# A change to a kernel

A Trainium2 kernel in raw Bass for eight cores. Each change is traced through the code before it is run; then its result is given, and at the end why.

## The inputs

From the reference program:

~~~python
kernel_name = 'mk_seq_preln_d1_jaxref_r8_187753'
_drawn_inputs = setup_inputs
def setup_inputs(seed: int=0):
    np.random.seed(seed)
    _w = jnp.asarray
    def _L0_attn_setup():
        import jax, jax.numpy as jnp
        import numpy as np
        N, L, D_IN, H, HD, D_OUT = (4, 256, 128, 16, 64, 128)
        DIM = H * HD
        key = jax.random.key(seed)
        ks = jax.random.split(key, 5)
        s_in = 1.0 / np.sqrt(D_IN)
        s_d = 1.0 / np.sqrt(DIM)
        return {'data': jax.random.normal(ks[0], (N, L, D_IN), jnp.float32), 'W_qkv': jax.random.uniform(ks[1], (D_IN, 3 * DIM), jnp.float32, -s_in, s_in), 'b_qkv': jax.random.uniform(ks[2], (3 * DIM,), jnp.float32, -s_in, s_in), 'W_out': jax.random.uniform(ks[3], (DIM, D_OUT), jnp.float32, -s_d, s_d), 'b_out': jax.random.uniform(ks[4], (D_OUT,), jnp.float32, -s_d, s_d)}
    _L0_attn_in = _L0_attn_setup()
    def _L0_ffn_setup():
        import jax, jax.numpy as jnp
        import numpy as np
        E = 8
        H = 128
        M = 256
        K = 2
        SE = 1
        BSZ, SEQ = (2, 128)
        W_SCALE = 0.02
        key = jax.random.key(seed)
        ks = jax.random.split(key, 9)
        return {'x': jax.random.normal(ks[0], (BSZ, SEQ, H), jnp.float32), 'gate_w': jax.random.normal(ks[1], (E, H), jnp.float32) * W_SCALE, 'beta': jnp.zeros((E,), jnp.float32), 'gate_proj_w': jax.random.normal(ks[2], (E, H, M), jnp.float32) * W_SCALE, 'up_proj_w': jax.random.normal(ks[3], (E, H, M), jnp.float32) * W_SCALE, 'down_proj_w': jax.random.normal(ks[4], (E, M, H), jnp.float32) * W_SCALE, 'shared_gate_w': jax.random.normal(ks[5], (SE, H, M), jnp.float32) * W_SCALE, 'shared_up_w': jax.random.normal(ks[6], (SE, H, M), jnp.float32) * W_SCALE, 'shared_down_w': jax.random.normal(ks[7], (SE, M, H), jnp.float32) * W_SCALE}
    _L0_ffn_in = _L0_ffn_setup()
    _d = {'L0_attn_data': _L0_attn_in['data'], 'L0_attn_W_qkv': _L0_attn_in['W_qkv'], 'L0_attn_b_qkv': _L0_attn_in['b_qkv'], 'L0_attn_W_out': _L0_attn_in['W_out'], 'L0_attn_b_out': _L0_attn_in['b_out'], 'L0_ffn_gate_w': _L0_ffn_in['gate_w'], 'L0_ffn_beta': _L0_ffn_in['beta'], 'L0_ffn_gate_proj_w': _L0_ffn_in['gate_proj_w'], 'L0_ffn_up_proj_w': _L0_ffn_in['up_proj_w'], 'L0_ffn_down_proj_w': _L0_ffn_in['down_proj_w'], 'L0_ffn_shared_gate_w': _L0_ffn_in['shared_gate_w'], 'L0_ffn_shared_up_w': _L0_ffn_in['shared_up_w'], 'L0_ffn_shared_down_w': _L0_ffn_in['shared_down_w']}
    _x0 = _d['L0_attn_data']
    _d['L0_attn_data'] = jax.random.normal(jax.random.fold_in(jax.random.key(seed), 1), (8, 512, 128), dtype=_x0.dtype)
    del _x0
    return _d
def setup_inputs(seed=0):
    import zlib
    import numpy as np
    out = dict(_drawn_inputs(seed))
    spreads = {'L0_ffn_beta': (0.0, 0.8)}
    factors = {'L0_attn_W_qkv': 3.154,
     'L0_attn_b_out': 3.063,
     'L0_ffn_gate_w': 8.0,
     'L0_ffn_gate_proj_w': 8.0,
     'L0_ffn_up_proj_w': 8.0,
     'L0_ffn_down_proj_w': 8.0,
     'L0_ffn_shared_gate_w': 6.906,
     'L0_ffn_shared_up_w': 6.82,
     'L0_ffn_shared_down_w': 6.831}
    for name, (base, spread) in spreads.items():
        noise = np.random.default_rng([zlib.crc32(name.encode()), seed]).standard_normal(out[name].shape)
        drawn = base * np.exp(spread * noise) if base else spread * noise
        out[name] = jnp.asarray(drawn.astype(out[name].dtype))
    for name, factor in factors.items():
        out[name] = (out[name] * factor).astype(out[name].dtype)
    return out
~~~

## The kernel

This version passes the check below. Parts that the changes do not touch are left out, as marked.

~~~python
from contextlib import ExitStack
import numpy as np
import concourse.bacc as bacc
import concourse.mybir as mybir
from concourse.bass_utils import run_bass_kernel_spmd
F32, F32R, F16, U32 = mybir.dt.float32, mybir.dt.float32r, mybir.dt.float16, mybir.dt.uint32
ALU, ACT, AX = mybir.AluOpType, mybir.ActivationFunctionType, mybir.AxisListType
NCORES = 8
P = 128
L = 512
D = 128
HD = 64
NPAIR = 8
DIM = 2 * HD * NPAIR
KT = L // P
NE, M = 8, 256
MT = M // P
NEXP = NE + 1
WE = 2 * M + MT * D
# ... lines 20 to 24 left out
def build_program():
# ... lines 26 to 29 left out
    xt_in = given("xt", (D, L))
    wqk_in = given("wqk", (D, NPAIR, 2, P))
    wv_in = given("wv", (D, DIM))
    wo_in = given("wo", (P, NPAIR, D))
    bias_in = given("bias", (P, 3 * NPAIR + 1))
    gate_in = given("gate", (P, 2 * NE))
    exp_in = given("experts", (NEXP, P, WE))
    out_t = nc.dram_tensor("out_t", (D, L), F32, kind="ExternalOutput").ap()
    ctx = ExitStack()
    with ctx:
# ... lines 40 to 45 left out
        def bank(name, cols=512):
            return ctx.enter_context(nc.psum_tensor(name, [P, cols], F32))
        def wait(eng, s, n):
            if n > 0:
                eng.wait_ge(s, n)
        xn = sb("xn", [P, KT, D], F32)
        xT = sb("xT", [P, 2, L], F32R)
        xT_hi, xT_lo = xT[:, 0], xT[:, 1]
        yT = sb("yT", [P, L], F32)
        raw = sb("raw", [P, 2 * DIM + DIM + NPAIR * D], F32)
        raw_qk = raw[:, 0:2 * DIM].rearrange("p (r s d) -> p r s d", r=NPAIR, s=2)
        raw_v = raw[:, 2 * DIM:3 * DIM]
        raw_wo = raw[:, 3 * DIM:].rearrange("p (r d) -> p r d", r=NPAIR)
        raw_exp = [raw[:, i * WE:(i + 1) * WE] for i in range(RAW_SLOTS)]
        wqk = sb("wqk_s", [P, NPAIR, 2, 2, P], F32R)
        wv = sb("wv_s", [P, 2, DIM], F32R)
        wo = sb("wo_s", [P, NPAIR, 2, D], F32R)
        w_exp = sb("w_exp", [P, NEXP, 2, WE], F32R)
        qk = sb("qk", [P, 2, 2, 4, L], F32R)
# ... lines 65 to 70 stand in the diff
        k_first, q_second, k_second = e32[:, 1, 0:L], e32[:, 0, 0:L], e32[:, 0, L:]
        o_sb = sb("o_sb", [P, KT, P], F32)
        m_row = sb("m_row", [2 * KT, P], F32R)
        mx = sb("mx", [P, 2, KT], F32)
        ones_first = w_exp[:, NEXP - 1, 0, 0:P]
        m_first = w_exp[:, NEXP - 1, 0, P:P + L]
        rec = sb("rec", [P, KT], F32)
        ident = sb("ident", [P, P], F32)
        bias = sb("bias_s", [P, 3 * NPAIR + 1], F32)
# ... lines 80 to 90 left out
        both = sb("both", [P, KT, 2, NE], F32)
# ... lines 92 to 98 left out
        hf = prob32[:, 0:4 * L].rearrange("p (b m q) -> p b m q", b=2, m=MT)
        cb = prob32[:, 4 * L:6 * L].rearrange("p (b q) -> p b q", b=2)
        o_out = prob32[:, 6 * L:7 * L]
        cT = nat[:, 0, 0]
        sel = nat[:, 0, 1:3].rearrange("r j (e m) -> r (j e) m", m=P)
        o_chan = raw[:, (RAW_SLOTS - 1) * WE:(RAW_SLOTS - 1) * WE + L]
        qk_pair, ox_pair = bank("qk_bank", 2 * L), bank("ox_bank", 2 * L)
        qv_bank, k_bank = qk_pair[:, 0:L], qk_pair[:, L:]
        o_bank, x_bank = ox_pair[:, 0:L], ox_pair[:, L:]
        s_bank = [bank(f"scores{i}", 2 * L) for i in range(2)]
        quarter = [b[:, s * L:(s + 1) * L] for b in s_bank for s in range(2)]
        H = L // 2
# ... lines 111 to 116 stand in the diff
        s_cst, s_oz, s_sel, s_eps, s_stat, s_mv, s_lv, s_rstd, s_xn = sems("identity o_zeros selectors eps stats mean_var log_var rstd normalised")
        s_tr, s_xh, s_xl, s_x2 = sems("x_transposed x_hi x_lo residual_by_tokens")
        s_whi, s_wsp = sems("w_hi w_split")
        s_v, s_vh, s_vl, s_ones, s_k2 = sems("v_done v_hi v_lo v_ones k2_ones")
        s_q, s_k, s_kf, s_ot, s_y, s_mt = sems("q_done k_done first_copies ot_done y_done mt_done")
        s_mm, s_sm, s_pv, s_exp = sems("max_mm scores_done pv_done exp_done")
        s_qh, s_kh, s_oh, s_mr = sems("q_hi k_hi o_hi mrow")
        s_ql, s_kl, s_ol, s_mx, s_on, s_rec, s_ya, s_pl, s_pd = sems("q_lo k_lo o_lo maxed o_norm o_rec y_acc p_lo p_lo_vector")
# ... lines 125 to 128 left out
        s_eh, s_el, s_ev = sems("expert_hi expert_lo expert_lo_vector")
# ... lines 130 to 139 left out
        def split3(pe, out_ap, sta_hi, sta_lo, mov_hi, mov_lo, start=True, stop=True):
            pe.matmul(out_ap, sta_hi, mov_hi, start=start, stop=False)
            pe.matmul(out_ap, sta_hi, mov_lo, start=False, stop=False)
            return pe.matmul(out_ap, sta_lo, mov_hi, start=False, stop=stop)
        x2_bank = (qv_bank, x_bank)
        xT_bank = (o_bank, quarter[1], quarter[1], o_bank)
        def ln_tiles(g):
            for i in range(HT):
                t = (g % 2) * HT + i
# ... lines 149 to 152 left out
        def ln_aggr(dve, g):
            dve.wait_ge(s_stat, HT * (g + 1))
            for t, _ in ln_tiles(g):
                dve.bn_aggr(mv[:, t, :], stats[:, t, :]).then_inc(s_mv, 1)
        def ln_rstd(act, g):
            ts = slice((g % 2) * HT, (g % 2 + 1) * HT)
            act.wait_ge(s_mv, HT * (g + 1))
            act.activation(logvar[:, ts], mv[:, ts, 1], ACT.Ln, bias=eps[:, 0:1]).then_inc(s_lv, 1)
            act.wait_ge(s_lv, g + 1)
            act.activation(rstd[:, ts], logvar[:, ts], ACT.Exp, scale=-0.5).then_inc(s_rstd, 1)
        def ln_norm(dve, g):
            dve.wait_ge(s_rstd, g + 1)
            for t, src in ln_tiles(g):
                dve.tensor_scalar(xn[:, t, :], src, mv[:, t, 0:1], rstd[:, t:t + 1],
                                  ALU.subtract, ALU.mult).then_inc(s_xn, 1)
        def ln_transpose(pe, g):
            for i, (t, _) in enumerate(ln_tiles(g)):
                pe.wait_ge(s_xn, HT * g + i + 1)
                last = pe.transpose(xT_bank[g][:, i * P:(i + 1) * P], xn[:, t, :], ident[:, :])
            last.then_inc(s_tr, 1)
# ... lines 173 to 175 left out
        def xT_low(dve, g):
            dve.wait_ge(s_xh, g + 1)
            dve.tensor_tensor(xT_lo[:, HALF[g % 2]], xT_bank[g][:, 0:H],
                              xT_hi[:, HALF[g % 2]].bitcast(F32), ALU.subtract).then_inc(s_xl, 1)
        FIRST, SECOND = 2, 4
        w_parts = [(wqk[:, 0, :, 0, :], wqk[:, 0, :, 1, :], raw_qk[:, 0]),
# ... lines 182 to 185 left out
                   (wo[:, :, 0, :], wo[:, :, 1, :], raw_wo)]
        def weight_hi(act, n):
            hi, _, src = w_parts[n]
            act.wait_ge(s_wr[n], 16)
            act.activation(hi, src, ACT.Copy).then_inc(s_whi, 1)
        def weight_lo(eng, n):
            hi, lo, src = w_parts[n]
            eng.wait_ge(s_whi, n + 1)
            eng.tensor_tensor(lo, src, hi.bitcast(F32), ALU.subtract).then_inc(s_wsp, 1)
        def expert_hi(act, n):
            act.wait_ge(s_er[n % RAW_SLOTS], 16 * (n // RAW_SLOTS + 1))
            act.activation(w_exp[:, n, 0], raw_exp[n % RAW_SLOTS], ACT.Copy).then_inc(s_eh, 1)
        def expert_lo(eng, n, part=slice(0, WE)):
            eng.wait_ge(s_eh, n + 1)
            return eng.tensor_tensor(w_exp[:, n, 1, part], raw_exp[n % RAW_SLOTS][:, part],
                                     w_exp[:, n, 0, part].bitcast(F32), ALU.subtract)
        def load_expert(sp, n):
            if n < RAW_SLOTS:
                sp.wait_ge(s_wsp, 4 if n == 0 else len(w_parts))
            else:
                sp.wait_ge(s_el, n - RAW_SLOTS + 1)
            sp.dma_start(raw_exp[n % RAW_SLOTS], exp_in[n]).then_inc(s_er[n % RAW_SLOTS], 16)
        VCHUNKS, VH, VT = 8, 4, 2
        def v_chunk(i):
# ... lines 210 to 216 stand in the diff
            hs, ts = v_chunk(i)
            return v_hl[:, ts, hs, (slice(0, HD), slice(HD + 1, VD))[part]]
        def max_pair(u, j):
            if u == 0:
                return s_bank[j % 2]
            return (ox_pair, qk_pair)[j % 2]
        def mt_at(u, h=0):
            if u == 0:
                return (o_bank[0:1, :], x_bank[0:HD + 1, :])[h]
            return k_bank[0:2 * KT, 0:P]
# ... lines 227 to 234 left out
        tail_o_bank = (o_bank, k_bank, o_bank, quarter[2])
        tail_ot_bank = (quarter[0], k_bank)
# ... lines 237 to 239 left out
        def qk_bank(u, s):
            return (o_bank, x_bank)[s] if u == 1 else (qv_bank, k_bank)[s]
        def pe_qk(pe, u):
            pe.wait_ge(s_wsp, u + 1 if u < FIRST else 4 if u < SECOND else 5)
            for s in range(2):
                w = wqk[:, u, s]
                if s == 1 and u > 1:
                    pe.wait_ge(s_mr, u + 1)
                split3(pe, qk_bank(u, s), w[:, 0], w[:, 1], xT_hi, xT_lo).then_inc((s_q, s_k)[s], 1)
        def pe_v(pe, i):
            hs, ts = v_chunk(i)
            cols = slice(hs.start * HD, hs.stop * HD)
            for j in range(VT):
                t = slice((ts.start + j) * P, (ts.start + j + 1) * P)
                last = split3(pe, v_bank(i)[:, j * VH * HD:(j + 1) * VH * HD], xT_hi[:, t], xT_lo[:, t],
                              wv[:, 0, cols], wv[:, 1, cols])
            last.then_inc(s_v, 1)
        def pe_max_first(pe, h, j):
            hs = slice(h * HD, (h + 1) * HD)
            for i in range(2):
                t = 2 * j + i
                pe.matmul(s_bank[j][:, i * L:(i + 1) * L], nat[hs, 0, 0, t * P:(t + 1) * P], nat[hs, 0, 2, :],
                          start=True, stop=True).then_inc(s_mm, 1)
        def pe_max(pe, u, j):
            for h in range(2):
                hs = slice(h * HD, (h + 1) * HD)
                pe.matmul(max_pair(u, j)[:, h * L:(h + 1) * L], nat[hs, u % 2, 0, j * P:(j + 1) * P], nat[hs, u % 2, 2, :],
                          start=True, stop=True).then_inc(s_mm, 1)
        def pe_mt_first(pe, h):
            for t in range(KT):
                last = pe.transpose(mt_at(0, h)[:, t * P:(t + 1) * P], o_sb[:, t, 0:(1, HD + 1)[h]], ident[:, :])
            last.then_inc(s_mt, 1)
        def pe_mt(pe, u):
            pe.wait_ge(s_mx, 4 * u + 4)
            pe.transpose(mt_at(u), mx[:, :, :], ident[:, :]).then_inc(s_mt, 1)
        def pe_scores_first(pe, i):
            h, half = piece(i)
            hs = slice(h * HD, (h + 1) * HD)
            dst = [s_bank[i % 2][:, j * L:(j + 1) * L] for j in range(2)]
            wait(pe, s_exp, i - 1)
            for j in range(2):
                ts = slice((2 * half + j) * P, (2 * half + j + 1) * P)
                split3(pe, dst[j], nat[hs, 0, 2, ts], nat[hs, 0, 3, ts], nat[hs, 0, 0, :], nat[hs, 0, 1, :], stop=False)
            pe.wait_ge(s_mr, h + 1)
            for j in range(2):
                last = pe.matmul(dst[j], ones_first[hs, :], m_first[hs, :], start=False, stop=True)
            last.then_inc(s_sm, 1)
        def pe_scores(pe, u, i):
            h, half = piece(i)
            wait(pe, s_exp, 4 * u + i - 1)
            pe.wait_ge(s_put[h][u % 2], put_count(u))
            pe.wait_ge(s_mp[h], 16 * u)
            R = HD + 1
            tiles, qs = (range(HT * half, HT * (half + 1)), slice(0, L)) if u < LAST else (range(KT), HALF[half])
            for at, t in enumerate(tiles):
                ts = slice(t * P, (t + 1) * P)
                n = qs.stop - qs.start
                dst = s_bank[i % 2][:, at * n:(at + 1) * n]
                pe.matmul(dst, k1[:, u % 2, h, ts], q1[:, u % 2, h, qs], start=True, stop=False)
                last = pe.matmul(dst, k2[0:R, u % 2, h, ts], q2[0:R, u % 2, h, qs], start=False, stop=True)
            last.then_inc(s_sm, 1)
        def pe_pv(pe, u, h, qs, bank=o_bank, first=0):
            for q in qs:
                dst = bank[:, (q - first) * (HD + 1):(q - first + 1) * (HD + 1)]
                for t in range(KT):
                    hi = prob[:, 0, h, t, q * P:(q + 1) * P]
                    lo = prob[:, 1, h, t, q * P:(q + 1) * P]
                    v = v_hl[:, t, 2 * u + h, :]
                    pe.matmul(dst, hi, v[:, 0:HD + 1], start=(t == 0), stop=False)
                    pe.matmul(dst[:, 0:HD], hi, v[:, HD + 1:], start=False, stop=False)
                    last = pe.matmul(dst, lo, v[:, 0:HD + 1], start=False, stop=(t == KT - 1))
            return last
        def pe_pv_first(pe, u, h):
            for i in range(2):
                wait_low(pe, 4 * u + 2 * h + i)
            if h == 0:
                pe.wait_ge(s_vl, 2 * (u // 2) + 2)
# ... lines 317 to 323 stand in the diff
                last = pe.transpose(ot_bank(u)[:, t * P:(t + 1) * P], o_sb[:, t, :], ident[:, :])
# ... lines 325 to 332 stand in the diff
            pe.wait_ge(s_qh, 1)
            pe.wait_ge(s_kh, 1)
            pe_max_first(pe, 0, 0)
            pe_max_first(pe, 0, 1)
            pe.wait_ge(s_wsp, 3)
            pe.wait_ge(s_ql, 1)
            pe_v(pe, 0)
            pe.wait_ge(s_mx, 1)
            pe_max_first(pe, 1, 0)
            pe.wait_ge(s_kf, 1)
            pe_v(pe, 1)
            pe.wait_ge(s_mx, 2)
# ... lines 345 to 347 left out
            pe.wait_ge(s_mx, 3)
            pe.wait_ge(s_kl, 1)
            pe.wait_ge(s_of, 3)
            pe_scores_first(pe, 0)
            pe.wait_ge(s_mx, 4)
# ... lines 353 to 355 left out
            pe.wait_ge(s_qh, 2)
            pe.wait_ge(s_kh, 2)
            pe.wait_ge(s_mr, 2)
            pe_max(pe, 1, 0)
            pe_scores_first(pe, 2)
            pe.wait_ge(s_vl, 2)
            pe_max(pe, 1, 1)
            pe.wait_ge(s_mx, 5)
            pe_max(pe, 1, 2)
            pe_scores_first(pe, 3)
            pe.wait_ge(s_mx, 6)
            pe_max(pe, 1, 3)
            pe.wait_ge(s_mx, 7)
            pe.wait_ge(s_ones, 1)
            pe_pv_first(pe, 0, 0)
            pe_pv(pe, 0, 0, range(KT)).then_inc(s_pv, 1)
            pe_mt(pe, 1)
            pe_qk(pe, 2)
# ... lines 374 to 462 stand in the diff
            wait_low(pe, 4 * LAST + n)
            if n < 3:
                pe.wait_ge(s_on, 2 * LAST - 1 + n)
            else:
                pe.wait_ge(s_exp, 4 * NPAIR)
            pe_pv(pe, LAST, h, range(j * HT, (j + 1) * HT), tail_o_bank[n], j * HT).then_inc(s_pv, 1)
        def pe_tail_ot(pe, j):
            pe.wait_ge(s_on, 2 * LAST + 3 + j)
            if j == 0:
                pe.wait_ge(s_exp, 4 * LAST + 3)
            for i in range(HT):
                last = pe.transpose(tail_ot_bank[j][:, i * P:(i + 1) * P], o_sb[:, j * HT + i, :], ident[:, :])
            last.then_inc(s_ot, 1)
        def pe_tail_x2(pe, j):
            pe.wait_ge(s_oc, j + 1)
            for i in range(HT):
                ts = slice((j * HT + i) * P, (j * HT + i + 1) * P)
                dst = x2_bank[j][:, i * D:(i + 1) * D]
                last = pe.matmul(dst, o_chan[:, ts], raw_wo[:, LAST], start=False, stop=(i == HT - 1))
            last.then_inc(s_x2, 1)
        def pe_tail(pe):
            pe_scores(pe, LAST, 1)
            pe.wait_ge(s_mr, LAST + 2)
            pe_pv_first(pe, LAST - 1, 1)
            pe_pv(pe, LAST - 1, 1, range(KT), k_bank).then_inc(s_pv, 1)
            pe_y(pe, LAST - 2)
# ... lines 489 to 503 stand in the diff
            pe_tail_ot(pe, 1)
            pe_tail_x2(pe, 0)
            keep_warm(pe, quarter[1], 2)
            pe_tail_x2(pe, 1)
# ... lines 508 to 512 left out
        def act_hi(act, u, s):
            act.wait_ge((s_q, s_k)[s], u + 1)
            if u == 2:
                act.wait_ge(s_sm, 4)
            elif u > 2:
                for h in range(2):
                    act.wait_ge(s_put[h][u % 2], put_count(u - 2))
            act.activation(nat[:, u % 2, 2 * s], qk_bank(u, s), ACT.Identity,
                           bias=bias[:, s * NPAIR + u:s * NPAIR + u + 1]).then_inc((s_qh, s_kh)[s], 1)
        def act_copy(act, dst, u, s):
            b = s * NPAIR + u
            act.activation(dst, qk_bank(u, s), ACT.Identity, bias=bias[:, b:b + 1]).then_inc(s_kf, 1)
        def act_vh(act, i):
            act.wait_ge(s_v, i + 1)
            act.activation(v_at(i, 0), v_bank4(i), ACT.Copy).then_inc(s_vh, 1)
        def prob_at(u, i, part):
            h, half = piece(i)
            if u < LAST:
                return prob[:, part, h, HT * half:HT * (half + 1), :]
            return prob[:, part, h, :, HALF[half]]
        router_steps = []
        def by_tile(u, t):
            return t.rearrange("p (t q) -> p t q", t=HT if u < LAST else KT)
        def act_exp(act, u, i):
            n, h = 4 * u + i, piece(i)[0]
            act.wait_ge(s_sm, n + 1)
            if n >= 2:
                wait_low(act, n - 2)
            wait(act, s_pv, 2 * u + h - 1)
            act.activation(e32[:, i % 2, :], s_bank[i % 2][:, :], ACT.Exp, scale=SCALE)
            act.activation(prob_at(u, i, 0), by_tile(u, s_bank[i % 2][:, :]), ACT.Exp, scale=SCALE).then_inc(s_exp, 1)
        def p_low(eng, u, i):
            eng.wait_ge(s_exp, 4 * u + i + 1)
            lows = s_pd if 4 * u + i in LOW_VECTOR else s_pl
# ... lines 547 to 554 stand in the diff
            act.wait_ge(s_el, RAW_SLOTS)
            act.activation(o_chan[:, HALF[j]], tail_ot_bank[j][:, 0:H], ACT.Identity,
# ... lines 557 to 564 stand in the diff
                                     scalar=bias[:, s * NPAIR + u:s * NPAIR + u + 1],
                                     in1=nat[:, u % 2, 2 * s].bitcast(F32), op0=ALU.add,
                                     op1=ALU.subtract).then_inc((s_ql, s_kl)[s], 1)
        def dve_vl(dve, i):
            dve.wait_ge(s_vh, i + 1)
            dve.tensor_tensor(v_at(i, 1), v_bank4(i), v_at(i, 0), ALU.subtract).then_inc(s_vl, 1)
        def dve_max(dve, u, j):
            if j == 0 and u > 1:
                dve.wait_ge(s_mt, u + 1)
            dve.wait_ge(s_mm, 8 * u + 2 * j + 2)
            out = mx[:, :, j] if u > 0 else o_sb[:, (j % 2) * 2:(j % 2) * 2 + 2, (j // 2) * HD]
            dve.reduce_max(out, max_pair(u, j)[:, :].rearrange("p (b k) -> p b k", b=2), AX.X).then_inc(s_mx, 1)
        def dve_mr_first(dve, h):
            dve.wait_ge(s_mt, h + 1)
            row = slice(h * HD, h * HD + 1)
            dve.tensor_scalar(m_first[row, :], mt_at(0, h)[row, :], -1.0, SHIFT, ALU.mult, ALU.add).then_inc(s_mr, 1)
        def dve_mr(dve, u):
            dve.wait_ge(s_mt, u + 2)
            for h in range(2):
                wait(dve, s_mp[h], 16 * (u - 1))
            dve.tensor_scalar(m_row[:, :], mt_at(u), -1.0, SHIFT, ALU.mult, ALU.add).then_inc(s_mr, 1)
        def dve_norm(dve, u, h, src, ts, n):
            dve.wait_ge(s_pv, n + 1)
            wait(dve, s_on, n)
            o3 = src.rearrange("p (q d) -> p q d", d=HD + 1)
            tiles = ts.stop - ts.start
            dve.reciprocal(rec[:, ts].unsqueeze(2), o3[:, :, HD:HD + 1]).then_inc(s_rec, 1)
            dve.wait_ge(s_rec, n + 1)
            wait(dve, s_ot, u)
            dve.tensor_tensor(o_sb[:, ts, h * HD:(h + 1) * HD], o3[:, :, 0:HD],
# ... lines 595 to 609 stand in the diff
            for j in range(3):
                dve_max(dve, 0, j)
            dve.wait_ge(s_of, 3)
            dve_mr_first(dve, 0)
            dve_max(dve, 0, 3)
            dve_vl(dve, 0)
            dve_mr_first(dve, 1)
            dve_vl(dve, 1)
            for j in range(4):
                dve_max(dve, 1, j)
            dve_mr(dve, 1)
            dve_norm_head(dve, 0, 0)
            dve.wait_ge(s_ql, 2)
            dve.wait_ge(s_kl, 2)
# ... lines 624 to 678 stand in the diff
                ln_stats(dve, 2 + j)
                ln_aggr(dve, 2 + j)
            for j in range(2):
# ... lines 682 to 684 left out
        def put(sp, u, h):
            sp.wait_ge(s_ql, u + 1)
            sp.wait_ge(s_kh, u + 1)
# ... lines 688 to 694 left out
            sp.wait_ge(s_kl, u + 1)
# ... lines 696 to 700 left out
        c_bank, y_bank = qv_bank, x_bank
        lg_bank = k_bank[:, 0:KT * NE].rearrange("p (t e) -> p t e", e=NE)
        ct_bank = o_bank[:, :]
        end_bank = (o_bank, c_bank)
        def logits(pe, j):
            for t in range(j * HT, (j + 1) * HT):
                ts = slice(t * P, (t + 1) * P)
                last = split3(pe, k_bank[:, t * NE:(t + 1) * NE], xT_hi[:, ts], xT_lo[:, ts], gsp[:, 0, :], gsp[:, 1, :])
            return last
        def bcast(pe, n):
            pe.wait_ge(s_sel, 2)
            pe.wait_ge(s_cx, 1)
            wait(pe, m_cr, n - 1)
# ... lines 714 to 719 left out
        def up_gate(pe, n, k, cols=slice(0, L)):
            g = slice(k * P, (k + 1) * P)
            wait(pe, m_silu, MT * (n - 1) + k + 1)
            return split3(pe, g_bank[k][:, cols], w_exp[:, n, 0, g], w_exp[:, n, 1, g], xT_hi[:, cols], xT_lo[:, cols])
        def up_value(pe, n, k, cols=slice(0, L)):
            u = slice(M + k * P, M + (k + 1) * P)
            wait(pe, m_h, MT * (n - 1) + k + 1)
            return split3(pe, u_bank[k][:, cols], w_exp[:, n, 0, u], w_exp[:, n, 1, u], xT_hi[:, cols], xT_lo[:, cols])
        def up(pe, n):
            wait_split(pe, n)
            if n == NEXP - 1:
# ... lines 731 to 735 left out
            for k in range(MT):
                up_gate(pe, n, k).then_inc(m_g, 1)
                if k == 0 and n == 1:
                    pe.wait_ge(s_rt, router_steps[0])
                    pe.wait_ge(s_cz, 1)
                    for t in range(KT):
                        last = pe.transpose(ct_bank[:, t * P:(t + 1) * P],
                                            c_pad[:, t].bitcast(F32), ident[:, :])
                    last.then_inc(s_ct, 1)
# ... lines 745 to 753 left out
        def down(pe, n):
            if n < NEXP - 1:
                for k in range(MT):
                    last = down_half(pe, n, k, y_bank, slice(0, L), False, n == NEXP - 2 and k == MT - 1)
                last.then_inc(m_dn, 1)
            else:
                pe.wait_ge(m_cr, NEXP - 1)
# ... lines 761 to 765 left out
        def h_high(act, n, k):
            act.wait_ge(m_h, MT * n + k + 1)
            wait(act, m_dn, n - 1)
            act.activation(h_sp[:, n % 2, 0, k], hf[:, n % 2, k], ACT.Copy).then_inc(m_hh, 1)
        LOW_POOL = (NEXP - 2, MT - 1)
        def h_low(eng, n, k):
# ... lines 772 to 774 left out
            eng.tensor_tensor(hs[:, 1, k], hf[:, n % 2, k], hs[:, 0, k].bitcast(F32), ALU.subtract).then_inc(lows, 1)
        def wait_h_low(eng, n, k):
            if (n, k) == LOW_POOL:
                eng.wait_ge(m_pl, 1)
            else:
                wait(eng, m_hl, MT * n + k + 1 - ((n, k) > LOW_POOL))
        EARLY = LAST - 1
        LATE = range(EARLY, NEXP)
        with nc.Block() as block:
            @block.sync
            def _(sp):
# ... lines 786 to 789 left out
                sp.dma_start(bias[:, :], bias_in).then_inc(s_bias, 16)
# ... lines 791 to 795 left out
                sp.dma_start(yT[:, :], xt_in).then_inc(s_xt, 16)
# ... lines 797 to 808 left out
                for n in range(NPAIR - 1, NEXP):
# ... lines 810 to 815 left out
            def _(pool):
# ... lines 817 to 825 left out
                pool.tensor_tensor(sel16[:, :], ident[:, 0:NE], ident[:, NE:2 * NE], ALU.add).then_inc(s_sel, 1)
                pool.memset(w_exp[:, NEXP - 1, 0, 0:P + L].bitcast(F32), 0.0).then_inc(s_of, 1)
# ... lines 828 to 834 left out
                pool.tensor_tensor(nat[:, 0, 3], k_first, nat[:, 0, 2].bitcast(F32), ALU.subtract).then_inc(s_kl, 1)
                pool.wait_ge(s_kf, 2)
                pool.wait_ge(s_ql, 1)
                pool.tensor_tensor(nat[:, 1, 1], q_second, nat[:, 1, 0].bitcast(F32), ALU.subtract).then_inc(s_ql, 1)
                pool.wait_ge(s_kf, 3)
                pool.tensor_tensor(nat[:, 1, 3], k_second, nat[:, 1, 2].bitcast(F32), ALU.subtract).then_inc(s_kl, 1)
                for n in (3, 4):
                    weight_lo(pool, n)
                for i in range(4):
                    p_low(pool, 0, i)
# ... lines 845 to 848 left out
                pool.tensor_tensor(gsp[:, 1, :], gate[:, 0:NE], gsp[:, 0, :].bitcast(F32), ALU.subtract).then_inc(s_gs, 1)
                for u in range(1, LAST):
                    for i in range(4):
                        if 4 * u + i not in LOW_VECTOR:
                            p_low(pool, u, i)
# ... lines 854 to 857 left out
                for i in (1, 2):
                    p_low(pool, LAST, i)
                pool.wait_ge(s_v, VCHUNKS)
                pool.memset(c_pad.bitcast(F32), 0.0).then_inc(s_cz, 1)
                pool.wait_ge(s_mm, 8 * LAST)
                for h in range(2):
                    pool.wait_ge(s_put[h][0], put_count(LAST - 1))
# ... lines 865 to 871 stand in the diff
                for n in range(1, NEXP - 1):
                    pool.wait_ge(m_cr, n)
                    for k in range(MT):
                        pool.wait_ge(m_silu, MT * n + k + 1)
                        wait(pool, m_h, MT * (n - 1) + k + 1)
# ... lines 877 to 879 left out
            def _(dve):
# ... lines 881 to 888 left out
                ln_norm(dve, 0)
                ln_norm(dve, 1)
                xT_low(dve, 0)
# ... lines 892 to 899 stand in the diff
                def step(ins):
                    ins.then_inc(s_rt, 1)
                    steps[0] += 1
# ... lines 903 to 907 left out
                n = step(dve.tensor_tensor(zb, lg_bank, by_expert(gate[:, NE:]), ALU.add))
# ... lines 909 to 914 left out
                plus = step(dve.tensor_scalar(sig, sig, 1.0, None, ALU.add))
# ... lines 916 to 923 left out
                n = step(dve.tensor_tensor(mask, both[:, :, 0, :], both[:, :, 1, :], ALU.add))
# ... lines 925 to 930 left out
                n = step(dve.tensor_tensor(c_hl[:, :, 1, :], cw, c_hl[:, :, 0, :].bitcast(F32), ALU.subtract))
                router_steps.append(n)
                for n in range(NEXP):
                    for k in range(MT):
                        dve.wait_ge(m_u, MT * n + k + 1)
                        weighted = 0 < n < NEXP - 1
# ... lines 937 to 944 left out
                        part = slice((n - 1) % 2 * (WE // 2), ((n - 1) % 2 + 1) * (WE // 2))
                        expert_lo(dve, LATE[(n - 1) // 2], part).then_inc(s_ev, 1)
                    if (n, 1) != LOW_POOL:
# ... lines 948 to 954 stand in the diff
                    dve.tensor_tensor(o_out[:, HALF[j]], end_bank[j][:, HALF[j]], cb[:, (NEXP - 1) % 2, HALF[j]], ALU.mult).then_inc(s_wt, 1)
                for j in range(2):
                    dve.wait_ge(s_wt, j + 1)
                    dve.tensor_tensor(o_out[:, HALF[j]], o_out[:, HALF[j]], yT[:, HALF[j]], ALU.add).then_inc(s_o, 1)
            @block.scalar
            def _(act):
# ... lines 961 to 969 left out
                for s in range(2):
                    act_hi(act, 0, s)
                weight_hi(act, 2)
                act_copy(act, k_first, 0, 1)
                act_hi(act, 1, 0)
                act_copy(act, q_second, 1, 0)
                act_hi(act, 1, 1)
                act_copy(act, k_second, 1, 1)
                for i in range(2):
                    act_vh(act, i)
                weight_hi(act, 3)
                weight_hi(act, 4)
                act.wait_ge(s_kl, 2)
                for i in range(4):
                    act_exp(act, 0, i)
                weight_hi(act, 5)
                for s in range(2):
                    act_hi(act, 2, s)
                act_vh(act, 2)
# ... lines 989 to 1018 stand in the diff
                act_exp(act, LAST, 1)
                act_exp(act, LAST, 2)
                act_oh(act, LAST - 1)
                act_exp(act, LAST, 3)
# ... lines 1023 to 1031 left out
                def silu(n, k):
# ... lines 1033 to 1035 left out
                    elif n == 1:
                        act.wait_ge(m_h, k + 1)
                    act.activation(sl[:, k], g_bank[k], ACT.Silu).then_inc(m_silu, 1)
                def c_read(n):
                    act.wait_ge(m_cb, n)
                    wait(act, m_sc, MT * (n - 2))
# ... lines 1042 to 1045 left out
                for n in range(1, NEXP):
# ... lines 1047 to 1053 left out
                    if n % 2 == 1 and n <= 2 * len(LATE):
                        expert_hi(act, LATE[n // 2])
                    h_high(act, n, 0)
                h_high(act, NEXP - 1, 1)
            @block.tensor
            def _(pe):
                pe.wait_ge(s_cst, 2)
                keep_warm(pe, k_bank, 15)
                ln_transpose(pe, 0)
                keep_warm(pe, k_bank, 2)
                ln_transpose(pe, 1)
# ... lines 1065 to 1073 stand in the diff
                for j in range(2):
                    pe.wait_ge(s_xl, 3 + j)
                    last = logits(pe, j)
                last.then_inc(s_lg, 1)
                up(pe, 0)
                pe.wait_ge(s_osp, 2)
                split3(pe, y_bank[:, :], wo[:, LAST, 0], wo[:, LAST, 1], oT[:, 0], oT[:, 1], stop=False)
                up(pe, 1)
                down(pe, 0)
                for n in range(2, NEXP):
# ... lines 1084 to 1086 left out
                down(pe, NEXP - 1)
    return nc
_PROGRAM = {}
def kernel(L0_attn_data, L0_attn_W_qkv, L0_attn_b_qkv, L0_attn_W_out, L0_attn_b_out, L0_ffn_gate_w,
# ... lines 1091 to 1096 left out
    wqk = w_qkv[:, :2 * DIM].reshape(D, 2, NPAIR, P).transpose(0, 2, 1, 3)
    bias = np.concatenate([b_qkv.reshape(3 * NPAIR, P).T, np.asarray(L0_attn_b_out).reshape(D, 1)], axis=1)
# ... lines 1099 to 1102 left out
    down = every[2].reshape(NEXP, MT, P, D).swapaxes(1, 2).reshape(NEXP, P, MT * D)
    shared = {
        "wqk": np.ascontiguousarray(wqk),
        "wv": np.ascontiguousarray(w_qkv[:, 2 * DIM:]),
        "wo": np.ascontiguousarray(partition_first(np.asarray(L0_attn_W_out))),
        "bias": np.ascontiguousarray(bias),
# ... lines 1109 to 1117 left out
~~~

## The check

Each version is built for the chip and then run in the instruction-level simulator with its race detector on. The run must end, and the outputs must be finite and agree with the reference within bounds. A version can fail by a data race, a semaphore race, a deadlock, NaN or inf, wrong values, a read of memory that it has not written, or a refusal by the build. The simulator fills memory that was never written with NaN and refuses most reads of bytes that still belong to an earlier tile.

## Change 1, to the kernel above

~~~diff
--- before.py
+++ after.py
@@ -65,6 +65,7 @@
         q1, q2, k1, k2 = (qk[:, :, :, j] for j in range(4))
         nat = sb("nat", [P, 2, 4, L], F32R)
         oT = sb("oT", [P, 2, L], F32R)
+        kept = w_exp[:, NEXP - 3:, :, :].rearrange("p n s w -> p (n s w)")
         v_hl = sb("v_hl", [P, KT, 2 * NPAIR, VD], F16)
         prob = sb("prob", [P, 2, 2, KT, L], F16)
         e32 = sb("e32", [P, 2, 2 * L], F32)
@@ -111,6 +112,9 @@
         HALF = [slice(j * H, (j + 1) * H) for j in range(2)]
         HT = KT // 2
         LAST = NPAIR - 1
+        KEPT = 4
+        def oT_at(u):
+            return kept[:, u * 2 * L:(u + 1) * 2 * L].rearrange("p (s q) -> p s q", s=2) if u < KEPT else oT
         s_x = sems("x_in0 x_in1")
         s_xt, s_bias, s_gate = sems("xt_in bias_in gate_in")
         s_wr = sems("raw_qk0_in raw_qk1_in raw_v_in raw_qk_second_in raw_qk_rest_in raw_wo_in")
@@ -210,7 +214,7 @@
             heads, tiles = (i // 2) * VH, (i % 2) * VT
             return slice(heads, heads + VH), slice(tiles, tiles + VT)
         def v_bank(i):
-            return (qv_bank, k_bank, x_bank, x_bank)[i] if i < 4 else qv_bank
+            return (qv_bank, k_bank)[i] if i < 2 else x_bank
         def v_bank4(i):
             return v_bank(i)[:, :].rearrange("p (t h d) -> p t h d", t=VT, d=HD)
         def v_at(i, part):
@@ -317,7 +321,7 @@
             if (u, h) != (LAST - 1, 1):
                 wait(pe, s_on, 2 * u + h)
         def ot_bank(u):
-            return x_bank if u < LAST - 1 else qv_bank
+            return x_bank if u < LAST - 2 else qv_bank
         def pe_ot(pe, u):
             pe.wait_ge(s_on, 2 * u + 2)
             for t in range(KT):
@@ -325,8 +329,10 @@
             last.then_inc(s_ot, 1)
         def pe_y(pe, u):
             pe.wait_ge(s_ol, u + 1)
-            pe.wait_ge(s_wsp, len(w_parts))
-            split3(pe, x_bank[:, :], wo[:, u, 0], wo[:, u, 1], oT[:, 0], oT[:, 1]).then_inc(s_y, 1)
+            o = oT_at(u)
+            last = split3(pe, x_bank[:, :], wo[:, u, 0], wo[:, u, 1], o[:, 0], o[:, 1], start=(u == KEPT), stop=(u == LAST - 1))
+            if u >= KEPT:
+                last.then_inc(s_y, 1)
         def pe_unit_first(pe):
             pe_qk(pe, 0)
             pe_qk(pe, 1)
@@ -374,89 +380,49 @@
             pe_v(pe, 2)
             pe.wait_ge(s_k2, 1)
             pe_scores(pe, 1, 0)
-        def pe_max_early(pe, w, on, ya, vl):
-            pe.wait_ge(s_qh, w + 1)
-            pe.wait_ge(s_kh, w + 1)
-            pe.wait_ge(s_on, on)
-            wait(pe, s_ya, ya)
-            wait(pe, s_vl, vl)
-            pe_max(pe, w, 0)
-            pe.wait_ge(s_ql, w + 1)
-            pe.wait_ge(s_kl, w + 1)
-            pe_max(pe, w, 1)
-        def pe_max_late(pe, v, on, ol, vl):
-            pe.wait_ge(s_mx, 4 * v + 1)
-            pe.wait_ge(s_on, on)
-            wait(pe, s_ol, ol)
+        def pe_max_early(pe, u, v):
+            pe.wait_ge(s_qh, v + 1)
+            pe.wait_ge(s_kh, v + 1)
+            pe.wait_ge(s_on, 2 * u - 1)
+            if u == 1:
+                pe.wait_ge(s_vl, 3)
+            else:
+                pe.wait_ge(s_ol, u - 1)
+            pe_max(pe, v, 0)
+            pe.wait_ge(s_ql, v + 1)
+            pe.wait_ge(s_kl, v + 1)
+            pe_max(pe, v, 1)
+        def pe_max_late(pe, u, v):
+            pe.wait_ge(s_on, 2 * u)
             pe_max(pe, v, 2)
             pe.wait_ge(s_mx, 4 * v + 2)
-            wait(pe, s_vl, vl)
             pe_max(pe, v, 3)
-        def pe_unit_second(pe):
-            u, v, w = 1, 2, 3
-            pe_max_early(pe, v, 1, 0, 3)
+        def pe_unit(pe, u):
+            v, w = u + 1, u + 2
+            pe_max_early(pe, u, v)
             pe_scores(pe, u, 1)
             pe.wait_ge(s_mx, 4 * v + 1)
-            pe_pv_first(pe, 0, 1)
-            pe_pv(pe, 0, 1, range(KT)).then_inc(s_pv, 1)
+            pe_pv_first(pe, u - 1, 1)
+            pe_pv(pe, u - 1, 1, range(KT)).then_inc(s_pv, 1)
             pe_scores(pe, u, 2)
-            pe_max_late(pe, v, 2, 0, 0)
+            pe_max_late(pe, u, v)
             pe_scores(pe, u, 3)
             pe.wait_ge(s_mx, 4 * v + 3)
-            pe_ot(pe, 0)
+            if w < NPAIR:
+                pe_v(pe, u + 2)
+            else:
+                pe.wait_ge(s_wsp, len(w_parts))
+                pe_y(pe, KEPT)
+                pe_y(pe, 0)
             pe_pv_first(pe, u, 0)
-            pe_pv(pe, u, 0, range(KT)).then_inc(s_pv, 1)
+            pe_pv(pe, u, 0, range(HT))
             pe_mt(pe, v)
-            pe_qk(pe, w)
-            pe.wait_ge(s_ol, 1)
-            pe_v(pe, 3)
-            pe_scores(pe, v, 0)
-        def pe_unit_third(pe):
-            u, v, w = 2, 3, 4
-            pe_max_early(pe, v, 3, 0, 4)
-            pe_scores(pe, u, 1)
-            pe_max_late(pe, v, 3, 1, 0)
-            pe_scores(pe, u, 2)
-            pe.wait_ge(s_mx, 4 * v + 3)
-            pe_y(pe, 0)
-            pe_pv_first(pe, u - 1, 1)
-            pe_pv(pe, u - 1, 1, range(KT)).then_inc(s_pv, 1)
-            pe_mt(pe, v)
-            pe_qk(pe, w)
-            pe_scores(pe, u, 3)
-            pe_max_early(pe, w, 2 * u, u - 1, 0)
-            pe_unit_end(pe, u)
-        def pe_unit(pe, u):
-            v, w = u + 1, u + 2
-            pe_max_late(pe, v, 2 * u - 1, u - 1, u + 2 if u <= LAST - 1 else 0)
-            pe_scores(pe, u, 1)
-            pe.wait_ge(s_mx, 4 * v + 3)
-            pe_y(pe, u - 2)
-            pe_mt(pe, v)
+            pe_pv(pe, u, 0, range(HT, KT)).then_inc(s_pv, 1)
+            if w < NPAIR:
+                pe.wait_ge(s_vl, u + 3)
+            pe_ot(pe, u - 1)
             if w < NPAIR:
                 pe_qk(pe, w)
-            pe_pv_first(pe, u - 1, 1)
-            pe_pv(pe, u - 1, 1, range(KT)).then_inc(s_pv, 1)
-            if w == NPAIR:
-                pe_scores(pe, u, 2)
-                pe_ot(pe, u - 1)
-                pe_scores(pe, u, 3)
-                pe_pv_first(pe, u, 0)
-                pe_pv(pe, u, 0, range(KT)).then_inc(s_pv, 1)
-                pe_scores(pe, v, 0)
-                return
-            pe_scores(pe, u, 2)
-            pe_max_early(pe, w, 2 * u, u - 1, 0)
-            pe_scores(pe, u, 3)
-            pe_unit_end(pe, u)
-        def pe_unit_end(pe, u):
-            v, w = u + 1, u + 2
-            pe.wait_ge(s_mx, 4 * w + 1)
-            pe_ot(pe, u - 1)
-            pe_pv_first(pe, u, 0)
-            pe_pv(pe, u, 0, range(KT)).then_inc(s_pv, 1)
-            pe.wait_ge(s_mx, 4 * w + 2)
-            pe_v(pe, u + 2)
             pe_scores(pe, v, 0)
         def pe_tail_pv(pe, h, j):
             n = 2 * h + j
@@ -489,15 +455,17 @@
             pe_scores(pe, LAST, 2)
             pe_ot(pe, LAST - 1)
             pe_scores(pe, LAST, 3)
+            pe_y(pe, 1)
             pe_tail_pv(pe, 0, 0)
             pe_tail_pv(pe, 0, 1)
-            pe.wait_ge(s_ya, LAST - 1)
+            pe_y(pe, 2)
+            pe_y(pe, 3)
             pe_y(pe, LAST - 1)
             pe_tail_pv(pe, 1, 0)
             keep_warm(pe, quarter[1], 3)
             pe_tail_pv(pe, 1, 1)
             pe_tail_ot(pe, 0)
-            pe.wait_ge(s_ya, LAST)
+            pe.wait_ge(s_ya, 1)
             for t in range(KT):
                 pe.matmul(x2_bank[t // HT][:, (t % HT) * D:(t % HT + 1) * D], yT[:, t * P:(t + 1) * P], ident[:, :],
                           is_transpose=True, start=(t % HT == 0), stop=False)
@@ -547,8 +515,8 @@
             eng.tensor_tensor(prob_at(u, i, 1), by_tile(u, e32[:, i % 2, :]), prob_at(u, i, 0), ALU.subtract).then_inc(lows, 1)
         def act_oh(act, u):
             act.wait_ge(s_ot, u + 1)
-            wait(act, s_y, u)
-            act.activation(oT[:, 0], ot_bank(u)[:, :], ACT.Identity,
+            wait(act, s_y, u - KEPT)
+            act.activation(oT_at(u)[:, 0], ot_bank(u)[:, :], ACT.Identity,
                            bias=bias[:, 2 * NPAIR + u:2 * NPAIR + u + 1]).then_inc(s_oh, 1)
         def act_oc(act, j):
             act.wait_ge(s_ot, LAST + j + 1)
@@ -557,8 +525,8 @@
                            bias=bias[:, 2 * NPAIR + LAST:2 * NPAIR + LAST + 1]).then_inc(s_oc, 1)
         def dve_ol(dve, u):
             dve.wait_ge(s_oh, u + 1)
-            dve.scalar_tensor_tensor(out=oT[:, 1], in0=ot_bank(u)[:, :], scalar=bias[:, 2 * NPAIR + u:2 * NPAIR + u + 1],
-                                     in1=oT[:, 0].bitcast(F32), op0=ALU.add, op1=ALU.subtract).then_inc(s_ol, 1)
+            dve.scalar_tensor_tensor(out=oT_at(u)[:, 1], in0=ot_bank(u)[:, :], scalar=bias[:, 2 * NPAIR + u:2 * NPAIR + u + 1],
+                                     in1=oT_at(u)[:, 0].bitcast(F32), op0=ALU.add, op1=ALU.subtract).then_inc(s_ol, 1)
         def dve_lo(dve, u, s):
             dve.wait_ge((s_qh, s_kh)[s], u + 1)
             dve.scalar_tensor_tensor(out=nat[:, u % 2, 2 * s + 1], in0=qk_bank(u, s),
@@ -595,15 +563,11 @@
                               rec[:, ts].unsqueeze(2).to_broadcast([P, tiles, HD]), ALU.mult).then_inc(s_on, 1)
         def dve_norm_head(dve, u, h, bank=o_bank):
             dve_norm(dve, u, h, bank[:, 0:KT * (HD + 1)], slice(0, KT), 2 * u + h)
-        def dve_ya(dve, u):
-            dve.wait_ge(s_y, u + 1)
-            if u == 0:
-                dve.wait_ge(s_xt, 16)
-                dve.scalar_tensor_tensor(out=yT[:, :], in0=x_bank[:, :], scalar=bias[:, 3 * NPAIR:], in1=yT[:, :],
-                                         op0=ALU.add, op1=ALU.add).then_inc(s_ya, 1)
-                return
-            dve.wait_ge(s_ya, u)
-            dve.tensor_tensor(yT[:, :], x_bank[:, :], yT[:, :], ALU.add).then_inc(s_ya, 1)
+        def dve_ya(dve):
+            dve.wait_ge(s_y, LAST - KEPT)
+            dve.wait_ge(s_xt, 16)
+            dve.scalar_tensor_tensor(out=yT[:, :], in0=x_bank[:, :], scalar=bias[:, 3 * NPAIR:], in1=yT[:, :],
+                                     op0=ALU.add, op1=ALU.add).then_inc(s_ya, 1)
         def dve_unit_first(dve):
             dve_lo(dve, 0, 0)
             dve.wait_ge(s_oz, 1)
@@ -624,55 +588,34 @@
             for s in range(2):
                 dve_lo(dve, 2, s)
             dve_vl(dve, 2)
-        def dve_unit_second(dve):
-            dve_max(dve, 2, 0)
-            dve_max(dve, 2, 1)
-            dve_norm_head(dve, 0, 1)
-            dve_max(dve, 2, 2)
-            dve_max(dve, 2, 3)
-            dve_mr(dve, 2)
-            dve_norm_head(dve, 1, 0)
-            dve_ol(dve, 0)
-            for s in range(2):
-                dve_lo(dve, 3, s)
-            dve_vl(dve, 3)
-            dve_max(dve, 3, 0)
-            dve_max(dve, 3, 1)
         def dve_unit(dve, u):
             v, w = u + 1, u + 2
+            dve_max(dve, v, 0)
+            dve_max(dve, v, 1)
+            dve_norm_head(dve, u - 1, 1)
             dve_max(dve, v, 2)
             dve_max(dve, v, 3)
-            dve_mr(dve, v) if u > 2 else dve_ya(dve, u - 2)
-            dve_ya(dve, u - 2) if u > 2 else dve_mr(dve, v)
-            if w < NPAIR and u > 2:
+            dve_mr(dve, v)
+            if w < NPAIR:
+                dve_vl(dve, u + 2)
+            dve_norm_head(dve, u, 0)
+            if w == NPAIR:
+                p_low(dve, u, 3)
+            dve_ol(dve, u - 1)
+            if w < NPAIR:
                 for s in range(2):
                     dve_lo(dve, w, s)
-            dve_norm_head(dve, u - 1, 1)
-            if w == NPAIR:
-                p_low(dve, u, 3)
-                dve_norm_head(dve, u, 0)
-                dve_ol(dve, u - 1)
-                return
-            if u == 2:
-                for s in range(2):
-                    dve_lo(dve, w, s)
-            dve_max(dve, w, 0)
-            dve_max(dve, w, 1)
-            dve_norm_head(dve, u, 0)
-            dve_ol(dve, u - 1)
-            dve_vl(dve, u + 2)
         def dve_tail_norm(dve, h, j):
             dve_norm(dve, LAST, h, tail_o_bank[2 * h + j][:, 0:HT * (HD + 1)], slice(j * HT, (j + 1) * HT), 2 * LAST + 2 * h + j)
         def dve_tail(dve):
             p_low(dve, LAST, 0)
             dve_norm_head(dve, LAST - 1, 1, k_bank)
-            dve_ya(dve, LAST - 2)
             dve_tail_norm(dve, 0, 0)
             dve_ol(dve, LAST - 1)
             dve_tail_norm(dve, 0, 1)
             p_low(dve, LAST, 3)
             dve_tail_norm(dve, 1, 0)
-            dve_ya(dve, LAST - 1)
+            dve_ya(dve)
             dve_tail_norm(dve, 1, 1)
             for j in range(2):
                 dve.wait_ge(s_x2, j + 1)
@@ -865,7 +808,7 @@
                 pool.wait_ge(s_sel, 1)
                 pool.tensor_copy(sel, sel16[:, :].unsqueeze(2).to_broadcast([P, NE, P])).then_inc(s_sel, 1)
                 pool.wait_ge(s_oc, 2)
-                pool.wait_ge(s_y, LAST)
+                pool.wait_ge(s_y, LAST - KEPT)
                 pool.tensor_copy(oT[:, 0], o_chan).then_inc(s_osp, 1)
                 pool.wait_ge(s_osp, 1)
                 pool.tensor_tensor(oT[:, 1], o_chan, oT[:, 0].bitcast(F32), ALU.subtract).then_inc(s_osp, 1)
@@ -892,8 +835,7 @@
                 xT_low(dve, 1)
                 dve.wait_ge(s_bias, 16)
                 dve_unit_first(dve)
-                dve_unit_second(dve)
-                for u in range(2, LAST):
+                for u in range(1, LAST):
                     dve_unit(dve, u)
                 dve_tail(dve)
                 steps = [0]
@@ -948,7 +890,7 @@
                         h_low(dve, n, 1)
                 dve.wait_ge(m_dn, NEXP - 1)
                 dve.tensor_tensor(yT[:, :], y_bank[:, :], yT[:, :], ALU.add).then_inc(s_ya, 1)
-                dve.wait_ge(s_ya, LAST + 1)
+                dve.wait_ge(s_ya, 2)
                 dve.wait_ge(m_cr, NEXP - 1)
                 for j in range(2):
                     dve.wait_ge(m_end, j + 1)
@@ -989,30 +931,15 @@
                 act_exp(act, 1, 0)
                 for u in range(1, LAST):
                     act_exp(act, u, 1)
-                    if u == 1:
-                        expert_hi(act, u - 1)
-                        act_exp(act, u, 2)
-                        act_exp(act, u, 3)
-                        act_oh(act, u - 1)
+                    expert_hi(act, u - 1)
+                    act_exp(act, u, 2)
+                    if u + 2 < VCHUNKS:
+                        act_vh(act, u + 2)
+                    act_exp(act, u, 3)
+                    act_oh(act, u - 1)
+                    if u + 2 < NPAIR:
                         for s in range(2):
                             act_hi(act, u + 2, s)
-                    elif u == 2:
-                        act_exp(act, u, 2)
-                        expert_hi(act, u - 1)
-                        for s in range(2):
-                            act_hi(act, u + 2, s)
-                        act_exp(act, u, 3)
-                        act_oh(act, u - 1)
-                    else:
-                        if u + 2 < NPAIR:
-                            for s in range(2):
-                                act_hi(act, u + 2, s)
-                        expert_hi(act, u - 1)
-                        act_exp(act, u, 2)
-                        act_exp(act, u, 3)
-                        act_oh(act, u - 1)
-                    if u + 2 < VCHUNKS:
-                        act_vh(act, u + 2)
                     if u + 1 < LAST:
                         act_exp(act, u + 1, 0)
                 act_exp(act, LAST, 0)
@@ -1065,9 +992,7 @@
                 keep_warm(pe, k_bank, 8)
                 pe.wait_ge(s_xl, 2)
                 pe_unit_first(pe)
-                pe_unit_second(pe)
-                pe_unit_third(pe)
-                for u in range(3, LAST):
+                for u in range(1, LAST):
                     pe_unit(pe, u)
                 pe_tail(pe)
                 pe.wait_ge(s_gs, 3)
~~~

### Trace

**Step 1. Hunks in order.**
- `kept`: a flat view of `w_exp` experts 6..8. `KEPT = 4`; `oT_at(u)` is a slice of `kept` for u<4, else `oT`.
- `v_bank`: chunks 2..7 all go to `x_bank`.
- `ot_bank`: u=5 moves to `qv_bank`.
- `pe_y`: one accumulation in `x_bank`; `s_y` increments only for u>=4.
- PE unit functions merged into `pe_unit`, u=1..6; `pe_pv(u,0)` split around `pe_mt`.
- Tail: `pe_y` 1, 2, 3 added; `s_ya` wait becomes 1.
- `act_oh`, `dve_ol`: write `oT_at(u)`; `s_y` wait is u-KEPT.
- `dve_ya`: a single instruction after `s_y` 3.
- DVE units merged. Pool waits `s_y` 3. Final DVE wait is `s_ya` 2. ACT order made uniform.

**Step 2. Bounds of `kept`.** WE = 512+256 = 768, so an expert is 1536 words and `kept` has 4608. `oT_at(3)` is 3072..4095, inside. It is F32R like `oT`, written by ACT and DVE and read by PE as [128,512]. There is no new allocation.

**Step 3. Does `oT_at(3)` destroy `ones_first`/`m_first`?** They occupy kept words 3072..3711. Their printed readers are `pe_scores_first`, all in unit 0. `act_oh(3)` waits `s_ot` 4, incremented by a PE transpose in unit 4. The Trainium skill's tensor engine page says matmuls complete in program order, so those reads are over.

**Step 4. Are experts 6..8 written while kept values are live?** ACT's loop runs `expert_hi(act, u - 1)` for u=1..6, so experts 0..5. Experts 6, 7, 8 come from `LATE[n // 2]` at n=1, 3, 5, after feed-forward work whose m_g counts PE produces behind `pe_tail`. The last kept read is `pe_y(pe, 3)` in that tail. The memset of expert 8 is guarded by `s_of` before unit 0 uses it. Pool lines 854-857 are left out; the low part needs `s_eh` in any case.

**Step 5. `x_bank` accumulation.** Issue order is y(4), y(0) in unit 6, then y(5), y(1), y(2), y(3), y(6) in the tail. Start is true only for 4, the first issued; stop only for 6, the last. A start by another group in this bank would lose sums. Between them PE writes o_bank (pv), k_bank (mt, pv(6,1), tail pv), qv_bank (ot 5 and 6) and the score banks. No `pe_v` or `pe_qk` exists at u=6. The bank stays untouched.

**Step 6. Is `x_bank` free at y(4)?** v=7: max j=2 fills `ox_pair`; PE waits `s_mx` 31, its reader. ot(4) was in x_bank, read by `dve_ol(4)`; `pe_max_early` waits `s_ol` 5. `s_wsp` = 6 is awaited before y(4). Closed.

**Step 7. `oT` reuse and `s_y`.** y(4), y(5), y(6) bring it to 1, 2, 3. `act_oh(5)` waits 1 and `act_oh(6)` waits 2, each covering the prior reader. Pool's write of `oT` waits 3, as does `dve_ya`. All seven matmul triples precede the third increment.

**Step 8. First trip, u=1.** max(2,0) needs qh/kh 3, `s_on` 1, `s_vl` 3 (V chunk 2 left x_bank). max(2,1) needs ql/kl 3, emptying qv and k. PE waits `s_mx` 9, then pv(0,1) in o_bank. max(2,2) waits `s_on` 2; max(2,3) waits `s_mx` 10. After `s_mx` 11, `pe_v(3)` takes x_bank. `pe_mt(2)` waits `s_mx` 12 before k_bank. `s_vl` 4 precedes ot(0) in x_bank. `pe_qk(3)` has qv free by `s_mx` 12 and waits `s_mr` 4 for k; mr(2) gives 2+1+1 = 4.

**Step 9. Can u=1 deadlock?** DVE order: max 0, 1, norm(0,1), max 2, 3, mr, vl(3), norm(1,0), ol(0), lo(3). norm(1,0) waits `s_pv` 3 and `s_ot` 1. PE issues both after waiting only `s_vl` 4, which is earlier on DVE. ACT's vh(3) precedes exp(1,3); `pe_v(3)` follows scores(1,3), which needs `s_exp` 6, exp(1,1). ACT then does oh(0), hi(3), exp(2,0), matching PE's ot, qk, scores. No cycle shows.

**Step 10. Middle trip, u=4.** `pe_max_early` waits `s_on` 7 (norm(3,0)) and `s_ol` 3 (ot(2) read from x_bank). `pe_v(6)` follows `s_mx` 23. pv(4,0) needs `s_vl` 6, chunk 5 from unit 3. ot(3) follows `s_vl` 7. `act_hi(6)` waits the put count of unit 4, whose low parts exist by then. `mx` is safe: `dve_max(6,0)` waits `s_mt` 7, which is mt(5).

**Step 11. Does splitting pv break o_bank?** Each q group begins with start at t=0 and finishes before the next q. A start clears bits, not data, as the PSUM page says, so finished columns survive. mt lies in k_bank. Only the second call increments `s_pv`, after all four q.

**Step 12. Last trip and tail.** ot(5) in qv_bank follows mt(7)'s `s_mx` 32, after max j=3 was read. ot(6) overwrites it after y(5), which waits `s_ol` 6. DVE does norm(6,0), `p_low(6,3)`, ol(5); pv(6,0) needs only lows (6,0),(6,1). pv(6,1) in k_bank waits `s_mr` 9.

y(6) waits `s_ol` 7: ol(6) follows tail norm(0,0), whose pv is issued before y(6), and oh(6), which needs `s_y` 2. `dve_ya` sits before norm(1,1) and needs only y(6). PE then waits `s_ya` 1 before overwriting x_bank; qv_bank is free by `s_ol` 7.

**Step 13. Counters and expert loads.** The final `s_ya` is 1+1 = 2, matching the wait. `expert_hi(u-1)` now precedes `act_hi(u+2)` in every unit. Loads 7 and 8 have their own sync loop, so 0..6 are interleaved with puts in lines 797-808, left out; nothing printed makes load u-1 need hi(u+2). V chunks i=3..7 are each issued once, with vh and vl in matching order.

**Step 14. Arithmetic.** `dve_ya` adds the attention sum of units 0..6, the bias and x once into `yT`, after `s_xt`. Unit 7 still enters through x2 and `wo[:, LAST]`. The total is the same sum.

**Step 15. Weighing.** No fault emerged. The riskiest access is the open sum in `x_bank` spanning unit 6 and the tail; it is closed by `start=(u == KEPT)` with ot(5) moved to `qv_bank`, and by the `s_mx` 31 wait. The kept values over `m_first` are ordered by `s_ot`. What remains is the unprinted sync and pool order. The forecast is a pass.

Verdict before the run: it passes the check (chance of passing: 87 in 100).

### Result

The version passed the check. It also gave the right result on a Trainium2 chip.

## Why change 1 passed

A near version failed with a data race:

~~~text
PsumBankConflict: PSUM bank conflict (core 0): PE WRITE(qk_bank) and the earlier DVE READ(qk_bank) both use PSUM bank 0, partitions 0-31, and nothing orders them: the earlier instruction is DVE instruction #54 and engine PE is only synchronized with DVE instructions through #53.
Prior Instruction I-510 : DVE TensorReduce wait:S[max_mm]>=32 out=[dt.float32@mx_set+3:[[8, 128], [4, 2]]] in=[dt.float32@qk_bank_set:[[1024, 128], [512, 2], [1, 512]]] op=AluOpType.max axis=AxisListType.X  update:S[maxed]++1
[cut]
~~~

From that version to this one:

~~~diff
--- before.py
+++ after.py
@@ -215,5 +215,5 @@
             return slice(heads, heads + VH), slice(tiles, tiles + VT)
         def v_bank(i):
-            return (qv_bank, k_bank, x_bank, x_bank)[i] if i < 4 else qv_bank
+            return (qv_bank, k_bank)[i] if i < 2 else x_bank
         def v_bank4(i):
             return v_bank(i)[:, :].rearrange("p (t h d) -> p t h d", t=VT, d=HD)
~~~

The most fragile place is where `pe_unit` issues a V chunk. For u=2, v=3: `pe_max_late` fills `ox_pair` with max(3,2) and `qk_pair` with max(3,3), then PE waits `s_mx` 4·3+3 = 15 and issues `pe_v(pe, u + 2)`, chunk 4. Count 15 is the reduce of max(3,2), so `ox_pair`, and `x_bank` in it, has been read. Count 16, the read of `qk_pair`, is not awaited until `pe_mt(3)`. The line `return (qv_bank, k_bank)[i] if i < 2 else x_bank` puts chunk 4 in the freed bank. The earlier ot(0) there was released by `s_ol` 1 in `pe_max_early`.

The near version sent chunks from 4 on to `qv_bank`. Its message names the TensorReduce waiting max_mm 32 = 8·3+2·3+2, output column 3, hence max(3,3). Its completion makes `s_mx` 16, and PE was synchronised one DVE instruction short. The PE write is not named, but the two versions differ only in the bank of V chunks 4 and later, and chunk 4 is the one issued between counts 15 and 16, so the write is one of its matmuls.

The deciding rule is in the message and the Trainium skill's PSUM page: two engines on one bank and quadrant need an order.

In the earlier kernel, `pe_unit_end` waited `s_mx` 4w+2 before `pe_v`, which for u=2 is 18, so the `qk_pair` reads were over.

The trace in hindsight. Steps 8 and 10 came closest: `pe_v(3)` after `s_mx` 11 and `pe_v(6)` after 23, though neither says why that count frees `x_bank` and not `qv_bank`. Step 15 ranked the open y sum higher.

Step 9, "after waiting only `s_vl` 4": PE also waits the probability lows, `s_on` 2 and `s_mx` 12, all met earlier. Step 12, "needs only y(6)": `dve_ya` also waits `s_xt` 16. Step 13, "in every unit": `act_hi` runs only for u=1..5.

Steps 4 and 13 leaned on left-out pool and sync lines. The result settles that doubt for the check, and the chip gave the right result.

To carry over. When a PSUM destination is reassigned or its wait is lowered, work out which reader's completion the awaited count stands for and check that this reader, or an earlier instruction that the count also covers (one of its engine, or one that its engine had waited for), made the last read of that very bank, not only of its alternating partner.
